# A change to a kernel

A Trainium2 kernel in raw Bass. Each change is traced through the code before it is run; then its result is given, and at the end why.

## The inputs

From the reference program:

~~~python
kernel_name = 'mk_perceiver_d1_seqx_r2_f409d2'
~~~

The reference program's inputs, by name, type and shape:

~~~text
x: float32 [32, 32, 1024]
ctx_2048: float32 [32, 257, 1024]
mask_BxS2_bk0: bool [32, 257]
L0_attn_Wq: float32 [1024, 1024]
L0_attn_Wk: float32 [1024, 1024]
L0_attn_Wv: float32 [1024, 1024]
L0_attn_Wo: float32 [1024, 1024]
L0_ffn_w_gate: float32 [4096, 1024]
L0_ffn_w_up: float32 [4096, 1024]
L0_ffn_w_down: float32 [1024, 4096]
~~~

## The kernel

This version passes the check below. Parts that the changes do not touch are left out, as marked.

~~~python
from contextlib import ExitStack
import concourse.bass as bass
from concourse import mybir
ALU = mybir.AluOpType
ACT = mybir.ActivationFunctionType
AX = mybir.AxisListType
F32 = mybir.dt.float32
F32R = mybir.dt.float32r
U8 = mybir.dt.uint8
P = 128
B, S, D, M = 32, 32, 1024, 257
MB = M // P * P
MT = MB // P
NT = B * S // P
BT = P // S
KD = D // P
HALF = 512
UNIT = 2048
H, DK = 16, 64
HG = 4
NG = H // HG
FT = HG * DK // P
DH = 4096
NC = DH // 256
SLOTS = 4
MC = MB + B
EXT = MB + P
PTW = MB + S
BIG = 1e30
CAUSAL_FILL = -3e38
EPS = 1e-5
CTX_UNITS = 2 * B
ATT_PAIRS = 4 * NG
CTX_USES = CTX_UNITS // SLOTS
ATT_USES = CTX_USES + ATT_PAIRS // SLOTS
FFN_SLOTS = 3
def build(nc, x_in, ctx_in, w_in, mask_in, ext_in, ext_t_in, out):
    stack = ExitStack()
    with stack:
        def sb(where, name, shape, dt=F32):
            return where.enter_context(nc.sbuf_tensor(name, shape, dt))
        def sem(name):
            return stack.enter_context(nc.semaphore(name))
        x = sb(stack, "x", [P, NT, D])
        raw = [sb(stack, f"raw{i}", [P, UNIT]) for i in range(SLOTS)]
# ... lines 46 to 59 left out
        cT_hi = [sb(a, f"cT_hi{i}", [P, 2, KD, MB], F32R) for i in range(2)]
        cT_lo = [sb(a, f"cT_lo{i}", [P, 2, KD, MB], F32R) for i in range(2)]
# ... lines 62 to 82 left out
        w_hi = [sb(stack, f"w_hi{i}", [P, UNIT], F32R) for i in range(2)]
        w_lo = [sb(stack, f"w_lo{i}", [P, UNIT], F32R) for i in range(2)]
# ... lines 85 to 105 left out
        ps = stack.enter_context(nc.psum_tensor("ps", [P, 8, HALF], F32))
# ... lines 107 to 110 left out
        split_done = [sem(f"split_done{i}") for i in range(SLOTS)]
        hi_done = sem("hi_done")
# ... lines 113 to 124 left out
        xt_psum = sem("xt_psum")
        xt_hi_done = sem("xt_hi_done")
        xt_ready = sem("xt_ready")
# ... lines 128 to 136 left out
        readout_free = sem("readout_free")
        q_done = sem("q_done")
# ... lines 139 to 154 left out
        wo_done = sem("wo_done")
        wo_free = sem("wo_free")
        gu_done = sem("gu_done")
# ... lines 158 to 162 left out
        down_added = sem("down_added")
        def sg(half):
            return xn[0][:, half * HALF:(half + 1) * HALF]
        def gf(half):
            return xn[1][:, half * HALF:(half + 1) * HALF]
        block = stack.enter_context(nc.Block())
        def turned_unit(t, b):
            if isinstance(t, int) and t == 0:
                return b, b, 0
            return (t * 8 + (b - 4), b, t * 2 - 1) if b < 2 else (t * 8 + (b - 2), b - 2, t * 2)
        def rows_unit(t, b):
            if isinstance(t, int) and t == NT - 1:
                return CTX_UNITS - 4 + b, b, CTX_USES - 1
            return (t * 8 + (6 + b), 2 + b, t * 2 + 1) if b < 2 else (t * 8 + (8 + b), b, t * 2 + 2)
        def scales_of(n, t):
            return (n - 1) * NT + max(t + 1, NT - 2 if n == 1 else 0)
        TURN_BANKS = {1: (0, 6, 4, 2, 6, 4, 6, 4), 2: (2, 2, 2, 2, 2, 2, 4, 2)}
        TURN_AFTER = {1: (None, None, None, None, 1, 2, 4, 5), 2: (None, 0, 1, 2, 3, 4, None, 5)}
        Q_BANKS = (0, 1, 4, 5)
        K_BANKS = (2, 3, 6, 7)
        TURNED_HEADS = slice(HG * DK, HG * DK + FT * P)
        @block.sync
        def _(sync):
            sync.dma_start(x[:, 0, :], x_in[:, 0, :]).then_inc(x_full[0], 16)
            for i in range(SLOTS):
                sync.dma_start(raw[i][:, :], ctx_in[i]).then_inc(raw_full[i], 16)
            with sync.Fori(1, CTX_USES) as u:
                for i in range(SLOTS):
                    sync.wait_ge(split_done[i], u)
                    sync.dma_start(raw[i][:, :], ctx_in[u * SLOTS + i]).then_inc(raw_full[i], 16)
            with sync.Fori(0, NG) as g:
                for i in range(SLOTS):
                    sync.wait_ge(split_done[i], g + CTX_USES)
                    sync.dma_start(raw[i][:, :], w_in[g * SLOTS + i]).then_inc(raw_full[i], 16)
            with sync.Fori(0, NC) as c:
                for i in range(FFN_SLOTS):
                    sync.wait_ge(split_done[i], c + ATT_USES)
                    sync.dma_start(raw[i][:, :], w_in[c * FFN_SLOTS + (ATT_PAIRS + i)])\
                        .then_inc(raw_full[i], 16)
            for t in range(NT):
                sync.wait_ge(down_added, 2 * NT * (NC - 1) + 2 * t + 2)
                sync.dma_start(out[t * P:(t + 1) * P, :], x[:, t, :]).then_inc(stored, 16)
            sync.wait_ge(stored, 16 * NT)
        @block.gpsimd
        def _(pool):
# ... lines 208 to 216 left out
            for b in range(BT):
                q = slice(b * S, (b + 1) * S)
                pool.wait_ge(const_done, 5 + b)
                pool.affine_select(out=causal[q, :], in_=causal[q, :], compare_op=ALU.is_ge,
                                   fill=CAUSAL_FILL, base=0, pattern=[[-1, S]],
                                   channel_multiplier=1).then_inc(const_done, 1)
            def lo(unit, dst, hi):
                n, slot, _ = unit
                pool.wait_ge(hi_done, n + 1)
                pool.tensor_tensor(dst, raw[slot][:, :], hi.bitcast(F32), ALU.subtract)\
                    .then_inc(split_done[slot], 1)
            def turned(t):
                lo(turned_unit(t, 3), flat(cT_lo[1][:, 1]), flat(cT_hi[1][:, 1]))
            def rows(t):
                lo(rows_unit(t, 3), flat(cN_lo[1][:, :, :]), flat(cN_hi[1][:, :, :]))
            def next_scale(t):
                pool.wait_ge(next_var_ready, t + 1)
                pool.tensor_tensor(rstd_next[:, :], var_next[:, :], minus_half[:, 0:1], ALU.pow)\
                    .then_inc(next_scale_ready, 1)
            def scales(n, t, tiles=1):
                part = slice(t + 1 - tiles, t + 1)
                count = (n - 1) * NT + t + 1
                pool.wait_ge(var_ready, count)
                pool.tensor_tensor(rstd[:, part, 0], mean_var[:, part, 1],
                                   minus_half[:, 0:tiles], ALU.pow).then_inc(pow_done, tiles)
                pool.wait_ge(pow_done, count)
                pool.tensor_tensor(shift[:, part, 0], mean_var[:, part, 0], rstd[:, part, 0], ALU.mult)\
                    .then_inc(mean_scaled, tiles)
                pool.wait_ge(mean_scaled, count)
                pool.tensor_scalar(shift[:, part, 0], shift[:, part, 0], -1.0, 1.0, ALU.mult, ALU.mult)\
                    .then_inc(scale_ready, tiles)
            pool.wait_ge(const_done, 5 + BT)
            next_scale(0)
            turned(0)
            next_scale(1)
            turned(1)
            next_scale(2)
            rows(0)
            with pool.Fori(2, NT - 1) as t:
                turned(t)
                next_scale(t + 1)
                rows(t - 1)
            turned(NT - 1)
            rows(NT - 2)
            scales(1, NT - 3, NT - 2)
            scales(1, NT - 2)
            def weights(slot, pair, wslot):
                pool.wait_ge(hi_done, pair + (CTX_UNITS + 1))
                pool.tensor_tensor(w_lo[wslot][:, :], raw[slot][:, :], w_hi[wslot][:, :].bitcast(F32),
                                   ALU.subtract).then_inc(split_done[slot], 1)
            weights(0, 0, 0)
            scales(1, NT - 1)
            pool.wait_ge(wo_free, 1)
            for i in range(2):
                pool.memset(att_z[i][:, :, :], 0.0).then_inc(z_zero, 1)
            with pool.Fori(0, NG - 1) as g:
                for i in range(SLOTS):
                    weights((i + 1) % SLOTS, g * SLOTS + (i + 1), (i + 1) % 2)
            for i in range(1, SLOTS):
                weights(i, (NG - 1) * SLOTS + i, i % 2)
            for t in range(4):
                scales(2, t)
            weights(0, ATT_PAIRS, 0)
            for t in range(4, NT):
                scales(2, t)
            for i in (1, 2, 3):
                weights(i % FFN_SLOTS, ATT_PAIRS + i, i % FFN_SLOTS)
            with pool.Fori(1, NC - 1) as c:
                for i in range(FFN_SLOTS):
                    k = (i + 1) % FFN_SLOTS
                    weights(k, c * FFN_SLOTS + (ATT_PAIRS + i + 1), k)
            for i in (1, 2):
                weights(i, (NC - 1) * FFN_SLOTS + ATT_PAIRS + i, i)
        @block.scalar
        def _(act):
            act.dma_start(xn[1][0:B, :], ext_in).then_inc(small_full[1], 16)
            act.dma_start(prob[:, 0:KD * B], ext_t_in).then_inc(small_full[2], 16)
            def hi(unit, dst):
                _, slot, use = unit
                act.wait_ge(raw_full[slot], (use + 1) * 16)
                act.activation(dst, raw[slot][:, :], ACT.Copy).then_inc(hi_done, 1)
            def turned(t, b):
                hi(turned_unit(t, b), flat(cT_hi[b // 2][:, b % 2]))
            def rows(t, b):
                hi(rows_unit(t, b), flat(cN_hi[b % 2][:, :, :]))
# ... lines 302 to 306 left out
            turned(0, 0)
            def tile(t, parity, first=False, last=False):
                if not last:
                    act.dma_start(x[:, t + 1, :], x_in[:, t + 1, :]).then_inc(x_full[1 - parity], 16)
                act.wait_ge(xt_psum, t + 1)
                act.activation(flat(xt_hi[:, :, :]), flat(ps[:, 0:2, :]), ACT.Copy).then_inc(xt_hi_done, 1)
                if first:
                    for b in range(1, BT):
# ... lines 315 to 346 left out
            tile(NT - 1, 1, last=True)
            def normalise(n, t):
                act.wait_ge(scale_ready, scales_of(n, t))
                if t > 1:
                    act.wait_ge(xt_psum, n * NT + t - 1)
                act.activation(xn[1][:, :], x[:, t, :], ACT.Identity, bias=shift[:, t, :],
                               scale=rstd[:, t, :]).then_inc(xn_odd_ready, 1)
# ... lines 354 to 357 left out
            def weights(slot, use, wslot):
                act.wait_ge(raw_full[slot], (use + 1) * 16)
                act.activation(w_hi[wslot][:, :], raw[slot][:, :], ACT.Copy).then_inc(hi_done, 1)
            def pair_split(g, n):
                weights(n % 4, g + (CTX_USES + n // 4), n % 2)
            act.wait_ge(scores_done, 2 * NT)
            def turned_hi(n, t):
                act.wait_ge(xt_psum, n * NT + t + 1)
                act.activation(xT_hi[:, :, t * P:(t + 1) * P], tile_psum(ps, TURN_BANKS[n][t]), ACT.Copy)\
                    .then_inc(xt_hi_done, 1)
# ... lines 368 to 373 left out
            def keep_queries(g, j):
                act.wait_ge(q_done, g * 4 + (j + 1))
                act.activation(qT[:, j % 2, (j // 2) * HALF:(j // 2 + 1) * HALF],
                               ps[:, Q_BANKS[j], :], ACT.Copy, scale=DK ** -0.5).then_inc(q_kept, 1)
            def group(g, last=False):
                def exps(st):
                    act.wait_ge(att_top_ready, g * 8 + (st + 1))
                    rowsof = flat3(att[st % 2])
                    for h in range(HG):
                        ins = act.activation(att_p[st % 2][:, h, :], rowsof[:, h * S:(h + 1) * S], ACT.Exp,
                                             bias=att_neg[st % 2][:, h:h + 1],
                                             accum_out=att_sum[st % 2][:, h:h + 1])
                    ins.then_inc(att_exp, 1)
                def keep_values(t):
                    act.wait_ge(v_done, g * 8 + (t + 1))
                    act.activation(v[:, t, :], ps[:, 5, 0:HG * DK], ACT.Copy).then_inc(v_kept, 1)
                keep_queries(g, 2)
                keep_queries(g, 3)
                pair_split(g, 2)
                act.wait_ge(k_done, g * 4 + 4)
                pair_split(g, 3)
                keep_values(0)
                for st in range(NT + 2):
                    if st >= 2:
                        act.wait_ge(oT_psum, g * 8 + (st - 1))
                        act.activation(flat(oT_hi[:, :, :]), ps[:, 4, TURNED_HEADS], ACT.Copy)\
                            .then_inc(oT_hi_done, 1)
                    if last and st >= 4:
                        turned_hi(2, st - 4)
                    if st < NT:
                        exps(st)
                    if st + 1 < NT:
                        keep_values(st + 1)
                    if st + 1 == NT - 1:
                        pair_split(g, 4)
                    if last and st % 2 == 0 and st >= 4:
                        normalise(2, st - 3)
                if not last:
                    keep_queries(g + 1, 0)
                    act.wait_ge(wo_done, (g + 1) * NT)
                    pair_split(g, 5)
                    keep_queries(g + 1, 1)
            keep_queries(0, 0)
            keep_queries(0, 1)
            with act.Fori(0, NG - 1) as g:
                group(g)
            group(NG - 1, last=True)
            turned_hi(2, NT - 2)
            normalise(2, NT - 1)
            turned_hi(2, NT - 1)
            act.wait_ge(wo_done, NG * NT)
            pair_split(NG - 1, 5)
            def chunk(c, first=False, last=False):
                for k in range(3):
                    if not (first and k == 0) and not (last and k == 2):
                        if k == 0:
                            act.wait_ge(gu_done, c * 4)
                        elif k == 2:
                            act.wait_ge(gu_done, c * 4 + 2)
                        elif not first:
                            act.wait_ge(down_done, c * 16)
                        nxt = (k + 1) % 3
                        weights(nxt, c + (ATT_USES + (k + 1) // 3), nxt)
                    if k < 2:
                        for half in range(2):
                            n = 2 * k + half
                            act.wait_ge(gu_done, c * 4 + (n + 1))
                            act.activation(sg(half), ps[:, 2 * n, :], ACT.Silu).then_inc(silu_done, 1)
                            act.wait_ge(h_done, c * 4 + (n + 1))
                            act.activation(h_hi[:, k, half * HALF:(half + 1) * HALF], gf(half), ACT.Copy)\
                                .then_inc(h_hi_done, 1)
            chunk(0, first=True)
            with act.Fori(1, NC - 1) as c:
                chunk(c)
            chunk(NC - 1, last=True)
        @block.tensor
        def _(pe):
            def three(dst, stat, moving, start, stop):
                pe.matmul(dst, stat[0], moving[0], start=start, stop=False)
                pe.matmul(dst, stat[0], moving[1], start=False, stop=False)
                return pe.matmul(dst, stat[1], moving[0], start=False, stop=stop)
            def unit_ready(unit):
                _, slot, use = unit
                pe.wait_ge(split_done[slot], use + 1)
            def turn(src, banks):
                for k in range(KD):
                    mm = pe.transpose(ps[:, banks + k // 4, (k % 4) * P:(k % 4 + 1) * P],
                                      src[:, k * P:(k + 1) * P], ident[:, :])
                mm.then_inc(xt_psum, 1)
            def readout(t, parity, batches):
                bank = (6, 2)[parity]
                for b in batches:
                    unit_ready(rows_unit(t, b))
                    for half in range(2):
                        for m in range(MT):
                            col = b * MB + m * P
                            mm = three(ps[:, bank + half, :],
                                       (pz_hi[:, col:col + P], pz_lo[:, col:col + P]),
                                       (cN_hi[b % 2][:, m, half * HALF:(half + 1) * HALF],
                                        cN_lo[b % 2][:, m, half * HALF:(half + 1) * HALF]),
                                       start=(b == 0 and m == 0), stop=False)
                    mm.then_inc(ctx_used, 1)
                if 3 in batches:
                    for half in range(2):
                        mm = three(ps[:, bank + half, :], (pe_hi[:, :], pe_lo[:, :]),
                                   (ext_hi[:, half * HALF:(half + 1) * HALF],
                                    ext_lo[:, half * HALF:(half + 1) * HALF]), start=False, stop=True)
                    mm.then_inc(readout_done, 1)
            def tile(t, parity, first=False):
                pe.wait_ge(xn_ready, t + 1)
                if not first:
                    pe.wait_ge(scores_read, t)
                turn(xn[0], 0)
                if not first:
                    pe.wait_ge(pt_ready, t)
                    pe.wait_ge(readout_free, t)
                    readout(t - 1, 1 - parity, (0, 1))
                pe.wait_ge(xt_ready, t + 1)
                if first:
                    pe.wait_ge(ext_done, 1)
# ... lines 494 to 498 left out
                for pair in range(2):
                    for b in (2 * pair, 2 * pair + 1):
                        unit_ready(turned_unit(t, b))
                    for k in range(KD):
                        mm = three(ps[:, pair, :].rearrange("p (b m) -> p b m", b=2),
                                   (xt_hi[:, k, :], xt_lo[:, k, :]),
                                   (cT_hi[pair][:, :, k, :], cT_lo[pair][:, :, k, :]),
                                   start=(k == 0), stop=(k == KD - 1))
                    mm.then_inc(scores_done, 1)
                if not first:
                    readout(t - 1, 1 - parity, (2, 3))
# ... lines 510 to 513 left out
            pe.wait_ge(const_done, 5)
            tile(0, 0, first=True)
            tile(1, 1)
            with pe.Fori(2, NT - 2, 2) as t:
# ... lines 518 to 520 left out
            tile(NT - 1, 1)
            def norm_tile(n, t):
                if t % 2:
                    pe.wait_ge(xn_odd_ready, (n - 1) * NT // 2 + t // 2 + 1)
                else:
                    pe.wait_ge(xn_ready, NT + (n - 1) * NT // 2 + t // 2 + 1)
                if TURN_AFTER[n][t] is not None:
                    pe.wait_ge(xt_ready, n * NT + TURN_AFTER[n][t] + 1)
                turn(xn[t % 2], TURN_BANKS[n][t])
            pe.wait_ge(pt_ready, NT)
            pe.wait_ge(readout_free, NT)
            readout(NT - 1, 1, (0, 1))
            pe.wait_ge(readout_free, NT + 1)
            for t in range(2):
                norm_tile(1, t)
            readout(NT - 1, 1, (2, 3))
            norm_tile(1, 2)
            pe.wait_ge(readout_free, NT + 2)
            norm_tile(1, 3)
            def stationary(slot, unit, k):
                at = (unit * KD + k) * P
                return w_hi[slot][:, at:at + P], w_lo[slot][:, at:at + P]
            def tokens(k, at, n):
                return xT_hi[:, k, at:at + n], xT_lo[:, k, at:at + n]
            def scores(g, st):
                for h in range(HG):
                    r = slice((h % 2) * DK, (h % 2 + 1) * DK)
                    mm = pe.matmul(ps[:, h % 2, (h // 2) * P:(h // 2 + 1) * P],
                                   qT[r, h // 2, st * P:(st + 1) * P],
                                   kT[r, h // 2, st * P:(st + 1) * P], start=True, stop=True)
                mm.then_inc(att_done, 1)
            def job(bank, pair, j, slices=range(KD)):
                for k in slices:
                    mm = three(ps[:, bank, :], stationary(pair % 2, j % 2, k),
                               tokens(k, (j // 2) * HALF, HALF), start=(k == 0), stop=(k == KD - 1))
                return mm
            def group(g, last=False):
                for j in (2, 3):
                    job(Q_BANKS[j], 0, j).then_inc(q_done, 1)
                pe.wait_ge(split_done[1], g + (CTX_USES + 1))
                for j in range(2 * FT):
                    if j == 2:
                        pe.wait_ge(wo_free, g * 8 + 1)
                    job(K_BANKS[j], 1, j).then_inc(k_done, 1)
                pe.wait_ge(split_done[2], g + (CTX_USES + 1))
                def values(t):
                    W = HG * DK
                    if t == 0:
                        pe.wait_ge(q_kept, g * 4 + 4)
                    else:
                        pe.wait_ge(v_kept, g * 8 + t)
                    for k in range(KD):
                        mm = three(ps[:, 5, 0:W], tokens(k, t * P, P),
                                   (w_hi[0][:, k * W:(k + 1) * W], w_lo[0][:, k * W:(k + 1) * W]),
                                   start=(k == 0), stop=(k == KD - 1))
                    mm.then_inc(v_done, 1)
                values(0)
                for st in range(NT + 2):
                    if st >= 2:
                        pe.wait_ge(o_ready, g * 8 + (st - 1))
                        for f in range(FT):
                            mm = pe.transpose(ps[:, 4, (FT + f) * P:(FT + f + 1) * P], o_sb[:, f * P:(f + 1) * P],
                                              ident[:, :])
                        mm.then_inc(oT_psum, 1)
                    if st == 0:
                        pe.wait_ge(k_kept, g * 4 + 4)
# ... lines 587 to 592 left out
                    if st == NT:
                        pe.wait_ge(split_done[0], g + (CTX_USES + 2))
                        if last:
                            pe.wait_ge(xt_ready, 2 * NT + 4)
                            job(0, 0, 0)
                        else:
                            job(Q_BANKS[0], 0, 0).then_inc(q_done, 1)
                    if st == NT + 1:
                        if last:
                            job(1, 0, 1, range(0, 3))
                        else:
                            job(Q_BANKS[1], 0, 1).then_inc(q_done, 1)
                    if 1 <= st <= NT:
                        pe.wait_ge(att_turned, g * 8 + st)
# ... lines 607 to 610 left out
                        for h in range(HG):
                            mm = pe.matmul(ps[:, 4, h * DK:(h + 1) * DK],
                                           att_z[(st - 1) % 2][:, (h % 2) * 2 + h // 2, :],
                                           v[:, st - 1, h * DK:(h + 1) * DK], start=True, stop=True)
                        mm.then_inc(pv_done, 1)
                    if st >= 2:
                        if st == 2:
                            pe.wait_ge(split_done[3], g + (CTX_USES + 1))
                        if st > NT:
                            pe.wait_ge(oT_ready, g * 8 + (st - 1))
                        pe.wait_ge(wo_free, g * 8 + (st - 1))
                        for f in range(FT):
                            for half in range(2):
                                at = f * D + half * HALF
                                mm = three(ps[:, 6 + half, :], (oT_hi[:, f, :], oT_lo[:, f, :]),
                                           (w_hi[1][:, at:at + HALF], w_lo[1][:, at:at + HALF]),
                                           start=(f == 0), stop=(f == FT - 1))
                        mm.then_inc(wo_done, 1)
                    if last and st >= 3:
                        norm_tile(2, st - 3)
            pe.wait_ge(split_done[0], CTX_USES + 1)
            pe.wait_ge(xt_ready, NT + 4)
            for j in range(2):
                job(Q_BANKS[j], 0, j).then_inc(q_done, 1)
                norm_tile(1, 4 + 2 * j)
                norm_tile(1, 5 + 2 * j)
            pe.wait_ge(xt_ready, 2 * NT)
            with pe.Fori(0, NG - 1) as g:
                group(g)
            group(NG - 1, last=True)
            job(1, 0, 1, range(3, KD)).then_inc(gu_done, 1)
            norm_tile(2, NT - 1)
            pe.wait_ge(xt_ready, 3 * NT)
            def chunk(c, first=False):
                for k in range(2):
                    pe.wait_ge(split_done[k], c + (ATT_USES + 1))
                    for half in range(2):
                        n = 2 * k + half
                        if not first:
                            pe.wait_ge(down_added, (c - 1) * 16 + (8 + 2 * n + 2))
                        if first and n == 0:
                            continue
                        for u in range(2):
                            mm = job(2 * n + u, k, 2 * half + u)
                        mm.then_inc(gu_done, 1)
                pe.wait_ge(split_done[2], c + (ATT_USES + 1))
                for i in range(2 * NT):
                    t, half = i // 2, i % 2
                    if i == 0:
                        pe.wait_ge(h_ready, c * 4 + 3)
                    if i == NT:
                        pe.wait_ge(h_ready, c * 4 + 4)
                    if i < 8:
                        pe.wait_ge(h_done, c * 4 + (i // 2 + 1))
                    else:
                        pe.wait_ge(down_added, c * 16 + (i - 7))
                    for k in range(2):
                        at = k * D + half * HALF
                        mm = three(ps[:, i % 8, :],
                                   (h_hi[:, k, t * P:(t + 1) * P], h_lo[:, k, t * P:(t + 1) * P]),
                                   (w_hi[2][:, at:at + HALF], w_lo[2][:, at:at + HALF]),
                                   start=(k == 0), stop=(k == 1))
                    mm.then_inc(down_done, 1)
            chunk(0, first=True)
            with pe.Fori(1, NC) as c:
                chunk(c)
        @block.vector
        def _(dve):
            own = [0, 0]
            class at:
                base = 0
            def mark(ins):
                own[0] += 1
                ins.then_inc(dve_own, 1)
            def settle():
                dve.wait_ge(dve_own, at.base + own[0])
            def lo(unit, dst, hi):
                n, slot, _ = unit
                dve.wait_ge(hi_done, n + 1)
                dve.tensor_tensor(dst, raw[slot][:, :], hi.bitcast(F32), ALU.subtract)\
                    .then_inc(split_done[slot], 1)
            def turned(t, b):
                lo(turned_unit(t, b), flat(cT_lo[b // 2][:, b % 2]), flat(cT_hi[b // 2][:, b % 2]))
            def rows(t, b):
                lo(rows_unit(t, b), flat(cN_lo[b % 2][:, :, :]), flat(cN_hi[b % 2][:, :, :]))
            def both_stats(dst, t):
                for half in range(2):
                    ins = dve.bn_stats(dst[:, half, :], x[:, t, half * HALF:(half + 1) * HALF])
                mark(ins)
            def tile_stats(t):
                both_stats(stats, t)
                settle()
                mark(dve.bn_aggr(mean_var[:, t, :], stats[:, :, :]))
                settle()
                dve.tensor_scalar(mean_var[:, t, 1:2], mean_var[:, t, 1:2], EPS, None, ALU.add)\
                    .then_inc(var_ready, 1)
            def next_normalise(t):
                dve.wait_ge(next_scale_ready, t + 1)
                dve.tensor_scalar(xn[0][:, :], x[:, t, :], mean_var_next[:, 0:1], rstd_next[:, :],
                                  ALU.subtract, ALU.mult).then_inc(xn_ready, 1)
            def normalise(n, t):
                dve.wait_ge(scale_ready, scales_of(n, t))
                dve.tensor_scalar(xn[0][:, :], x[:, t, :], mean_var[:, t, 0:1], rstd[:, t, :],
                                  ALU.subtract, ALU.mult).then_inc(xn_ready, 1)
            dve.wait_ge(x_full[0], 16)
            both_stats(stats_next, 0)
# ... lines 717 to 724 left out
            dve.tensor_tensor(extT[:, :, 1, :], prob[:, 0:KD * B].rearrange("p (k b) -> p k b", b=B),
                              extT[:, :, 0, :].bitcast(F32), ALU.subtract).then_inc(ext_done, 1)
            turned(0, 0)
            def add_readout(t, parity):
                dve.wait_ge(readout_done, t + 1)
                settle()
                for half in range(2):
                    part = x[:, t, half * HALF:(half + 1) * HALF]
                    ins = dve.scalar_tensor_tensor(out=part, in0=ps[:, (6, 2)[parity] + half, :],
                                                   scalar=inv_valid[parity][:, 0:1], in1=part,
                                                   op0=ALU.mult, op1=ALU.add)
                ins.then_inc(readout_free, 1)
            def tile(t, parity, early=False, first=False, last=False):
                dve.wait_ge(xt_hi_done, t + 1)
                dve.tensor_tensor(flat(xt_lo[:, :, :]), flat(ps[:, 0:2, :]),
                                  flat(xt_hi[:, :, :]).bitcast(F32), ALU.subtract).then_inc(xt_ready, 1)
                if first:
                    turned(0, 1)
                    turned(0, 2)
                    dve.wait_ge(small_full[0], 16)
                    dve.memset(inv_valid[1][:, :], 0.0).then_inc(readout_free, 2)
                if not first:
                    turned(t, 2)
# ... lines 748 to 759 left out
                if not early:
                    dve.wait_ge(readout_free, t + 1)
                if not last:
                    dve.tensor_scalar(var_next[:, :], mean_var_next[:, 1:2], EPS, None, ALU.add)\
# ... lines 764 to 787 left out
                dve.scalar_tensor_tensor(out=fill[:, MB:MC], in0=ps[:, 5, EXT + B:EXT + 2 * B],
                                         scalar=D ** -0.5, in1=fill[:, MB:MC], op0=ALU.mult,
                                         op1=ALU.add)
                dve.scalar_tensor_tensor(out=sc_sb[:, MB:MC], in0=ps[:, 5, EXT:EXT + B],
                                         scalar=D ** -0.5, in1=mask[:, t, MB:MC], op0=ALU.mult,
                                         op1=ALU.mult).then_inc(scores_read, 1)
                dve.wait_ge(scores_read, t + 1)
                settle()
                mark(dve.tensor_tensor(sc_sb[:, :], sc_sb[:, :], fill[:, :], ALU.add))
                settle()
                dve.tensor_reduce(neg_top[:, :], sc_sb[:, :], AX.X, ALU.max, negate=True)\
                    .then_inc(top_ready, 1)
                if not last:
                    turned(t + 1, 1)
                rows(t, 0)
                dve.wait_ge(exp_done, t + 1)
                mark(dve.reciprocal(inv[:, :], total[:, :]))
                settle()
                mark(dve.tensor_scalar(inv_valid[parity][:, :], inv[:, :], valid[:, t, :], None, ALU.mult))
                dve.wait_ge(pt_hi_done, t + 1)
                if first:
                    dve.wait_ge(const_done, 4)
                dve.tensor_tensor(blocks(pz_lo), turned_psum(ps), blocks(pz_hi).bitcast(F32), ALU.subtract)
                dve.tensor_tensor(pe_lo[:, :], ps[0:B, 5, MB:MB + P], pe_hi[:, :].bitcast(F32),
                                  ALU.subtract).then_inc(pt_ready, 1)
                rows(t, 1)
            tile(0, 0, early=True, first=True)
            tile(1, 1, early=True)
            start = own[0]
            with dve.Fori(2, NT - 2, 2) as t:
                at.base = (t - 2) * (TWO_TILE_MARKS // 2)
                for parity in range(2):
                    tile(t + parity, parity)
                assert own[0] - start == TWO_TILE_MARKS, own[0] - start
            at.base = TWO_TILE_MARKS * ((NT - 4) // 2 - 1)
            tile(NT - 2, 0)
            tile(NT - 1, 1, last=True)
            def turned_lo(n, t):
                dve.wait_ge(xt_hi_done, n * NT + t + 1)
                dve.tensor_tensor(xT_lo[:, :, t * P:(t + 1) * P], tile_psum(ps, TURN_BANKS[n][t]),
                                  xT_hi[:, :, t * P:(t + 1) * P].bitcast(F32), ALU.subtract)\
                    .then_inc(xt_ready, 1)
            settle()
            dve.tensor_scalar(mean_var[:, 0:NT - 2, 1], mean_var[:, 0:NT - 2, 1], EPS, None, ALU.add)\
                .then_inc(var_ready, NT - 2)
            add_readout(NT - 2, 0)
            dve.wait_ge(readout_free, NT + 1)
            tile_stats(NT - 2)
            normalise(1, 0)
            rows(NT - 1, 2)
            rows(NT - 1, 3)
            dve.wait_ge(xt_psum, NT + 1)
            normalise(1, 2)
            add_readout(NT - 1, 1)
            for t in range(3):
                turned_lo(1, t)
            dve.wait_ge(readout_free, NT + 2)
            dve.memset(inv_once[:, :], 0.0).then_inc(wo_free, 1)
            turned_lo(1, 3)
            tile_stats(NT - 1)
            for t in range(4, NT):
                if t % 2 == 0:
                    dve.wait_ge(xt_psum, NT + t - 1)
                    normalise(1, t)
                turned_lo(1, t)
            def group(g, last=False):
                for j in range(2 * FT):
                    dve.wait_ge(k_done, g * 4 + (j + 1))
                    dve.tensor_copy(kT[:, j % 2, (j // 2) * HALF:(j // 2 + 1) * HALF], ps[:, K_BANKS[j], :])\
                        .then_inc(k_kept, 1)
                for st in range(NT + 2):
                    two = st % 2
                    if st >= 2:
                        dve.wait_ge(oT_hi_done, g * 8 + (st - 1))
                        dve.tensor_tensor(flat(oT_lo[:, :, :]), ps[:, 4, TURNED_HEADS],
                                          flat(oT_hi[:, :, :]).bitcast(F32), ALU.subtract)\
                            .then_inc(oT_ready, 1)
                    if st < NT:
                        dve.wait_ge(att_done, g * 8 + (st + 1))
                        for b in range(BT):
                            q = slice(b * S, (b + 1) * S)
                            src = ps[q, 0:2, 0:2 * P].rearrange("p e (h k) -> p e h k", h=2)
                            ins = dve.tensor_tensor(
                                att[two][q, :, :, :], src[:, :, :, b * S:(b + 1) * S],
                                causal[q, :].unsqueeze(1).unsqueeze(1).broadcast_to([S, 2, 2, S]), ALU.add)
                        ins.then_inc(att_read, 1)
                        dve.wait_ge(att_read, g * 8 + (st + 1))
                        dve.tensor_reduce(att_neg[two][:, :],
                                          flat3(att[two]).rearrange("p (h k) -> p h k", h=HG), AX.X,
                                          ALU.max, negate=True).then_inc(att_top_ready, 1)
                    if last and st >= 4:
                        turned_lo(2, st - 4)
                    if st < NT:
                        dve.wait_ge(att_exp, g * 8 + (st + 1))
                        for b in range(BT):
                            q = slice(b * S, (b + 1) * S)
                            ins = dve.transpose(att_z[two][q, :, b * S:(b + 1) * S], att_p[two][q, :, :])
                        ins.then_inc(att_turned, 1)
                        mark(dve.reciprocal(att_inv[two][:, :], att_sum[two][:, :]))
                        settle()
                    if last and st % 2 and st >= 3:
                        if st > 3:
                            dve.wait_ge(xt_psum, 2 * NT + st - 4)
                        normalise(2, st - 3)
                    if 1 <= st <= NT:
                        dve.wait_ge(pv_done, g * 8 + st)
                        by = att_inv[(st - 1) % 2][:, :].rearrange("p (e h) -> p h e", e=2)
                        dve.tensor_tensor(o_sb[:, :].rearrange("p (h e d) -> p h e d", h=2, e=2),
                                          ps[:, 4, 0:HG * DK].rearrange("p (h e d) -> p h e d", h=2, e=2),
                                          by.unsqueeze(3).broadcast_to([P, 2, 2, DK]), ALU.mult)\
                            .then_inc(o_ready, 1)
                    if st >= 2:
                        dve.wait_ge(wo_done, g * 8 + (st - 1))
                        for half in range(2):
                            part = x[:, st - 2, half * HALF:(half + 1) * HALF]
                            ins = dve.tensor_tensor(part, ps[:, 6 + half, :], part, ALU.add)
                        ins.then_inc(wo_free, 1)
                        if last:
                            dve.wait_ge(wo_free, g * 8 + st)
                            tile_stats(st - 2)
            dve.wait_ge(z_zero, 2)
            dve.wait_ge(const_done, 5 + BT)
            start = own[0]
            base = at.base
            with dve.Fori(0, NG - 1) as g:
                at.base = g * GROUP_MARKS + base
                group(g)
                assert own[0] - start == GROUP_MARKS, own[0] - start
            at.base = base + GROUP_MARKS * (NG - 2)
            group(NG - 1, True)
            turned_lo(2, NT - 2)
            turned_lo(2, NT - 1)
            def chunk(c, first=False):
                for k in range(2):
                    for half in range(2):
                        n = 2 * k + half
                        cols = slice(half * HALF, (half + 1) * HALF)
                        dve.wait_ge(silu_done, c * 4 + (n + 1))
                        dve.tensor_tensor(gf(half), sg(half), ps[:, 2 * n + 1, :], ALU.mult)\
                            .then_inc(h_done, 1)
                        dve.wait_ge(h_hi_done, c * 4 + (n + 1))
                        dve.tensor_tensor(h_lo[:, k, cols], gf(half), h_hi[:, k, cols].bitcast(F32),
                                          ALU.subtract).then_inc(h_ready, 1)
                for i in range(2 * NT):
                    t, half = i // 2, i % 2
                    part = x[:, t, half * HALF:(half + 1) * HALF]
                    dve.wait_ge(down_done, c * 16 + (i + 1))
                    if not first:
                        dve.wait_ge(down_added, (c - 1) * 16 + (i + 1))
                    dve.tensor_tensor(part, ps[:, i % 8, :], part, ALU.add).then_inc(down_added, 1)
            chunk(0, first=True)
            with dve.Fori(1, NC) as c:
                chunk(c)
TWO_TILE_MARKS = 18
GROUP_MARKS = 8
def flat(ap):
    n = len(ap.shape)
    names = "abcd"[:n - 1]
    return ap if n == 2 else ap.rearrange(f"p {' '.join(names)} -> p ({' '.join(names)})")
def flat3(t):
    return t[:, :, :, :].rearrange("p a b c -> p (a b c)")
def tile_psum(ps, bank):
    return ps[:, bank:bank + 2, :].rearrange("p e (k n) -> p (e k) n", n=P)
def blocks(padded):
    return padded[:, :].rearrange("p (b r) -> p b r", b=BT)[:, :, 0:MB]\
        .rearrange("p b (m n) -> p b m n", n=P)[:, :, :, 0:S]
def turned_psum(ps):
    return ps[:, 5, 0:MB].rearrange("p (m b n) -> p b m n", m=MT, b=BT)
def kernel(x, ctx_2048, mask_BxS2_bk0, L0_attn_Wq, L0_attn_Wk, L0_attn_Wv, L0_attn_Wo,
# ... lines 957 to 962 left out
    turned = ctx[:, :MB].transpose(0, 2, 1).reshape(B, KD, P, MB).transpose(0, 2, 1, 3).reshape(B, P, UNIT)
# ... lines 964 to 973 left out
    def tiles_of(w, first, n):
        part = np.asarray(w)[first * P:(first + n) * P]
        return part.reshape(n, P, KD, P).transpose(3, 0, 2, 1).reshape(P, -1)
    def moving(w, first, n):
        part = np.asarray(w)[first * P:(first + n) * P]
        return part.reshape(n * P, KD, P).transpose(2, 1, 0).reshape(P, -1)
    def by_input(w, first, n):
        part = np.asarray(w)[:, first * P:(first + n) * P]
        return part.reshape(D, n, P).transpose(2, 1, 0).reshape(P, -1)
# ... lines 983 to 1003 left out
    args = [nc.dram_tensor(f"in_{n}", arr.shape, mybir.dt.from_np(arr.dtype), kind="ExternalInput").ap()
            for n, arr in arrays.items()]
    out = nc.dram_tensor("out", (B * S, D), F32, kind="ExternalOutput").ap()
# ... lines 1007 to 1010 left out
~~~

## The check

Each version is built for the chip and then run in the instruction-level simulator with its race detector on. The run must end, and the outputs must be finite and agree with the reference within bounds. A version can fail by a data race, a semaphore race, a deadlock, NaN or inf, wrong values, a read of memory that it has not written, or a refusal by the build. The simulator fills memory that was never written with NaN and refuses most reads of bytes that still belong to an earlier tile.

## Change 1, to the kernel above

~~~diff
--- before.py
+++ after.py
@@ -227,6 +227,8 @@
                     .then_inc(split_done[slot], 1)
             def turned(t):
                 lo(turned_unit(t, 3), flat(cT_lo[1][:, 1]), flat(cT_hi[1][:, 1]))
+            def turned_second(t):
+                lo(turned_unit(t, 1), flat(cT_lo[0][:, 1]), flat(cT_hi[0][:, 1]))
             def rows(t):
                 lo(rows_unit(t, 3), flat(cN_lo[1][:, :, :]), flat(cN_hi[1][:, :, :]))
             def next_scale(t):
@@ -249,13 +251,16 @@
             next_scale(0)
             turned(0)
             next_scale(1)
+            turned_second(1)
             turned(1)
             next_scale(2)
             rows(0)
+            turned_second(2)
             with pool.Fori(2, NT - 1) as t:
                 turned(t)
                 next_scale(t + 1)
                 rows(t - 1)
+                turned_second(t + 1)
             turned(NT - 1)
             rows(NT - 2)
             scales(1, NT - 3, NT - 2)
@@ -429,7 +434,7 @@
                         if k == 0:
                             act.wait_ge(gu_done, c * 4)
                         elif k == 2:
-                            act.wait_ge(gu_done, c * 4 + 2)
+                            act.wait_ge(gu_done, c * 4 + (3 if first else 2))
                         elif not first:
                             act.wait_ge(down_done, c * 16)
                         nxt = (k + 1) % 3
@@ -437,7 +442,7 @@
                     if k < 2:
                         for half in range(2):
                             n = 2 * k + half
-                            act.wait_ge(gu_done, c * 4 + (n + 1))
+                            act.wait_ge(gu_done, c * 4 + (3 if first and n == 1 else n + 1))
                             act.activation(sg(half), ps[:, 2 * n, :], ACT.Silu).then_inc(silu_done, 1)
                             act.wait_ge(h_done, c * 4 + (n + 1))
                             act.activation(h_hi[:, k, half * HALF:(half + 1) * HALF], gf(half), ACT.Copy)\
@@ -530,9 +535,9 @@
             pe.wait_ge(pt_ready, NT)
             pe.wait_ge(readout_free, NT)
             readout(NT - 1, 1, (0, 1))
+            norm_tile(1, 0)
             pe.wait_ge(readout_free, NT + 1)
-            for t in range(2):
-                norm_tile(1, t)
+            norm_tile(1, 1)
             readout(NT - 1, 1, (2, 3))
             norm_tile(1, 2)
             pe.wait_ge(readout_free, NT + 2)
@@ -549,10 +554,10 @@
                                    qT[r, h // 2, st * P:(st + 1) * P],
                                    kT[r, h // 2, st * P:(st + 1) * P], start=True, stop=True)
                 mm.then_inc(att_done, 1)
-            def job(bank, pair, j, slices=range(KD)):
+            def job(bank, pair, j, slices=range(KD), at=0, n=HALF):
                 for k in slices:
-                    mm = three(ps[:, bank, :], stationary(pair % 2, j % 2, k),
-                               tokens(k, (j // 2) * HALF, HALF), start=(k == 0), stop=(k == KD - 1))
+                    mm = three(ps[:, bank, at:at + n], stationary(pair % 2, j % 2, k),
+                               tokens(k, (j // 2) * HALF + at, n), start=(k == 0), stop=(k == KD - 1))
                 return mm
             def group(g, last=False):
                 for j in (2, 3):
@@ -629,30 +634,29 @@
                     if last and st >= 3:
                         norm_tile(2, st - 3)
             pe.wait_ge(split_done[0], CTX_USES + 1)
+            pe.wait_ge(xt_ready, NT + 2)
+            job(Q_BANKS[0], 0, 0, at=0, n=2 * P)
             pe.wait_ge(xt_ready, NT + 4)
-            for j in range(2):
-                job(Q_BANKS[j], 0, j).then_inc(q_done, 1)
-                norm_tile(1, 4 + 2 * j)
-                norm_tile(1, 5 + 2 * j)
+            job(Q_BANKS[0], 0, 0, at=2 * P, n=2 * P).then_inc(q_done, 1)
+            norm_tile(1, 4)
+            norm_tile(1, 5)
+            job(Q_BANKS[1], 0, 1, range(0, 3))
+            norm_tile(1, 6)
+            norm_tile(1, 7)
+            job(Q_BANKS[1], 0, 1, range(3, KD)).then_inc(q_done, 1)
             pe.wait_ge(xt_ready, 2 * NT)
             with pe.Fori(0, NG - 1) as g:
                 group(g)
             group(NG - 1, last=True)
             job(1, 0, 1, range(3, KD)).then_inc(gu_done, 1)
-            norm_tile(2, NT - 1)
-            pe.wait_ge(xt_ready, 3 * NT)
-            def chunk(c, first=False):
-                for k in range(2):
-                    pe.wait_ge(split_done[k], c + (ATT_USES + 1))
-                    for half in range(2):
-                        n = 2 * k + half
-                        if not first:
-                            pe.wait_ge(down_added, (c - 1) * 16 + (8 + 2 * n + 2))
-                        if first and n == 0:
-                            continue
-                        for u in range(2):
-                            mm = job(2 * n + u, k, 2 * half + u)
-                        mm.then_inc(gu_done, 1)
+            def gate_up(c, k, half, first=False):
+                n = 2 * k + half
+                if not first:
+                    pe.wait_ge(down_added, (c - 1) * 16 + (8 + 2 * n + 2))
+                for u in range(2):
+                    mm = job(2 * n + u, k, 2 * half + u)
+                mm.then_inc(gu_done, 1)
+            def down(c):
                 pe.wait_ge(split_done[2], c + (ATT_USES + 1))
                 for i in range(2 * NT):
                     t, half = i // 2, i % 2
@@ -671,9 +675,21 @@
                                    (w_hi[2][:, at:at + HALF], w_lo[2][:, at:at + HALF]),
                                    start=(k == 0), stop=(k == 1))
                     mm.then_inc(down_done, 1)
-            chunk(0, first=True)
+            pe.wait_ge(split_done[1], ATT_USES + 1)
+            pe.wait_ge(xt_ready, 3 * NT - 1)
+            job(4, 1, 0)
+            norm_tile(2, NT - 1)
+            job(5, 1, 1).then_inc(gu_done, 1)
+            pe.wait_ge(xt_ready, 3 * NT)
+            for k in range(2):
+                gate_up(0, k, 1, first=True)
+            down(0)
             with pe.Fori(1, NC) as c:
-                chunk(c)
+                for k in range(2):
+                    pe.wait_ge(split_done[k], c + (ATT_USES + 1))
+                    for half in range(2):
+                        gate_up(c, k, half)
+                down(c)
         @block.vector
         def _(dve):
             own = [0, 0]
@@ -797,8 +813,6 @@
                 settle()
                 dve.tensor_reduce(neg_top[:, :], sc_sb[:, :], AX.X, ALU.max, negate=True)\
                     .then_inc(top_ready, 1)
-                if not last:
-                    turned(t + 1, 1)
                 rows(t, 0)
                 dve.wait_ge(exp_done, t + 1)
                 mark(dve.reciprocal(inv[:, :], total[:, :]))
@@ -831,11 +845,11 @@
             dve.tensor_scalar(mean_var[:, 0:NT - 2, 1], mean_var[:, 0:NT - 2, 1], EPS, None, ALU.add)\
                 .then_inc(var_ready, NT - 2)
             add_readout(NT - 2, 0)
-            dve.wait_ge(readout_free, NT + 1)
-            tile_stats(NT - 2)
             normalise(1, 0)
             rows(NT - 1, 2)
             rows(NT - 1, 3)
+            dve.wait_ge(readout_free, NT + 1)
+            tile_stats(NT - 2)
             dve.wait_ge(xt_psum, NT + 1)
             normalise(1, 2)
             add_readout(NT - 1, 1)
@@ -845,11 +859,14 @@
             dve.memset(inv_once[:, :], 0.0).then_inc(wo_free, 1)
             turned_lo(1, 3)
             tile_stats(NT - 1)
-            for t in range(4, NT):
-                if t % 2 == 0:
-                    dve.wait_ge(xt_psum, NT + t - 1)
-                    normalise(1, t)
-                turned_lo(1, t)
+            for t in (4, 6):
+                dve.wait_ge(xt_psum, NT + t - 1)
+                normalise(1, t)
+                if t == 6:
+                    turned_lo(1, 4)
+                    turned_lo(1, 5)
+            turned_lo(1, 6)
+            turned_lo(1, 7)
             def group(g, last=False):
                 for j in range(2 * FT):
                     dve.wait_ge(k_done, g * 4 + (j + 1))
~~~

### Trace

**1. The hunks in order.**
- Pool: new `turned_second(t)` writes `cT_lo[0][:, 1]` from `raw[1]` and `cT_hi[0][:, 1]`, incrementing `split_done[1]`. It is called for tiles 1 and 2, then `t + 1` in the loop.
- Activation `chunk`: in the first chunk, the `gu_done` thresholds for k=2 and n=1 become 3.
- PE: `norm_tile(1, 0)` moves ahead of the wait `readout_free >= NT + 1`.
- PE: `job` gains `at` and `n`; the first query job is cut by columns and the second by k, with `norm_tile(1, 4..7)` placed between.
- PE: `chunk` becomes `gate_up` and `down`. The first chunk issues n=2 (banks 4, 5) early, around `norm_tile(2, NT - 1)`, behind a wait on `split_done[1]`.
- Vector: `turned(t + 1, 1)` is removed, `tile_stats(NT - 2)` moves later, and `normalise(1, 6)` moves ahead of `turned_lo(1, 4)`.

**2. Do the counts of `split_done[1]` still hold?** `turned_unit(t,1)` is unit 8t-3, slot 1, use 2t-1; `turned_unit(t,3)` is unit 8t+1, slot 1, use 2t. Vector does use 0. Pool then does 1 and 2 (tile 1), 3 (tile 2's second), and in the loop t=2: use 4, then 5; t=4: 8, then 9; t=6: 12, then 13. After the loop, `turned(7)` does 14, and Vector's `rows(7,1)` does 15. The removed Vector calls ran for t=0..6, seven in all, and seven Pool calls replace them. The total is 16 = `CTX_USES`. Each use needs a reload that `sync.wait_ge(split_done[i], u)` orders after the previous one, so the change of incrementing engine lets no count arrive early.

**3. Can Pool stall or overwrite?** Its waits on `hi_done` ask for units 3, 5, 9, 11, 13, 17, 19, 21, ... 53, 57, 59, which rise. `next_scale(t + 1)` still follows `turned(t)`; the added wait for unit 8t+5 comes before one for 8t+9 that was already next on that queue. For the old contents of `cT_lo[0][:, 1]`, the line `pool.wait_ge(hi_done, n + 1)` puts the write behind Activation's overwrite of `cT_hi[0][:, 1]`, which the same score matmuls read. Activation's own wait before that overwrite is in the partly omitted `tile`, so this part stays unseen. The operands are SBUF, legal for GpSimd.

**4. Does removing the Vector call lose a wait?** It loses `hi_done >= 8t+6`. The next call, `rows(t, 0)`, waits for 8t+7 on the same rising count. No `mark` was in it, so `TWO_TILE_MARKS` stays 18.

**5. `norm_tile(1, 0)` early.** It writes banks 0 and 1. Vector's `pt_ready` of tile 7 comes after `scores_read`, and PE waits `pt_ready >= 8`. Its input needs `xn_ready >= 9`, from `normalise(1, 0)`, now ahead of `tile_stats(6)`; that needs `scale_ready >= 6`, supplied by `scales(1, NT - 3, NT - 2)`. `norm_tile(1, 1)` uses banks 6 and 7 and remains behind `readout_free >= 9`. `tile_stats(6)` also keeps its wait of 9. No new hazard shows.

**6. Split query jobs.** `job(Q_BANKS[0], 0, 0, at=0, n=2 * P)` reads tokens 0..255 after `xt_ready >= 10`, so `turned_lo(1, 0)` and `turned_lo(1, 1)` have finished, reading bank 0 included. The second half reads 256..511 after 12. Does its `start` destroy the first half? The Trainium skill's PSUM page says the first-matmul flag clears the written bits of the bank and not its data; the first half has finished accumulating, so it survives. The second query job uses bank 1 with `start` only at k=0 and `stop` at k=7; turns between go to banks 6, 7 and 4, 5.

**7. The reordered Vector loop.** `normalise(1, 6)` waits `xt_psum >= 13`, met by `norm_tile(1, 4)`, the thirteenth turn. That turn needs `xt_ready >= 10` and `xn_ready >= 11`, both earlier. `norm_tile(1, 6)` needs `xt_ready >= 13`, from `turned_lo(1, 4)`, and `norm_tile(1, 7)` needs 14, from `turned_lo(1, 5)`. Neither waits back on tile 6. No cycle here on the printed lines.

**8. Activation's `gu_done` thresholds.** The new first-chunk order is n=0 (1), n=2 (2), n=1 (3), n=3 (4). Activation waits 1, 3, 3, 4. The k=2 wait of 3 guards overwriting `w_hi[0]`, last read by n=1. These agree.

**9. What does the new wait before `norm_tile(2, NT - 1)` need?** PE now runs:
`pe.wait_ge(split_done[1], ATT_USES + 1)`, then `job(4, 1, 0)`, then `norm_tile(2, NT - 1)`.
`ATT_USES` is 16 + 16/4 = 20, so the wait is for 21. The context gives 16 increments and the attention pairs in slot 1 (1, 5, 9, 13) give 4. The twenty-first is Pool's `weights(1, ATT_PAIRS + 1, 1)`, pair 17, which waits `hi_done >= 17 + 65 = 82`.

**10. Who supplies `hi_done` = 82?** The context units give 64; pairs 0..16 bring it to 81. Pair 17 is `pair_split(NG - 1, 5)`: g=3, 3*4+5 = 17, slot 1. On Activation the untouched order is:
`turned_hi(2, NT - 2)`, `normalise(2, NT - 1)`, `turned_hi(2, NT - 1)`, `act.wait_ge(wo_done, NG * NT)`, `pair_split(NG - 1, 5)`.

**11. Can Activation get there?** `turned_hi(2, 7)` does `act.wait_ge(xt_psum, n * NT + t + 1)`, that is 24. Turns give 8 in the context phase, 8 for norm 1, and in the last group `norm_tile(2, st - 3)` for st=3..9 gives tiles 0..6, reaching 23. The twenty-fourth is `norm_tile(2, 7)`, which stands on PE behind the wait of step 9.
The cycle is: PE waits for Pool's split of pair 17; Pool waits for Activation's hi of pair 17; Activation waits for `xt_psum` 24; only PE's later turn increments it. The Trainium skill's overview gives each engine its own instruction stream with its own program counter, so a later instruction cannot pass an unmet wait on its stream. Before the change, `norm_tile(2, NT - 1)` preceded the wait on `split_done`, and no cycle existed.

**12. Could an omitted line break the cycle?** An extra `hi_done` increment would shift the counts: groups split pairs n=2..5, covering 2..17, leaving pairs 0 and 1 for the omitted lines. No spare increment fits. The omitted turns likewise fit the 8 + 8 + 8 count exactly.

**13. The remaining first-chunk accesses.** `job(4, 1, 0)` waits `xt_ready >= 23`, so banks 4 and 5, holding the turned tile 6, have been read. Operands and banks are sound, but PE never gets there.

**14. Weighing.** The cycle in steps 9 to 11 holds on every schedule and lies on the only path to the feed-forward part. The Pool move's omitted ordering is at most a possible concern. The forecast is a deadlock among PE, Pool and Activation at the start of the first feed-forward chunk.

Verdict before the run: it deadlocks (chance of passing: 3 in 100).

### Result

The version deadlocked.

~~~text
DeadlockException: Deadlock detected!
simulate(): machine quiescent with 21 timeline(s) still parked — deadlock:
  core 0 I-3427: parked on SemWait { wait: SyncWait { sync_type: semaphore, id: 111, ant_name: Some("split_done1"), wait_mode: sem_ge_imm, wait_value: Some(21), wait_reg: None }, receive_overhead_ns: 12 }
  core 0 I-376: parked on SemWait { wait: SyncWait { sync_type: semaphore, id: 114, ant_name: Some("hi_done"), wait_mode: sem_ge_imm, wait_value: Some(82), wait_reg: None }, receive_overhead_ns: 35 }
  core 0 I-5079: parked on SemWait { wait: SyncWait { sync_type: semaphore, id: 128, ant_name: Some("xt_hi_done"), wait_mode: sem_ge_imm, wait_value: Some(24), wait_reg: None }, receive_overhead_ns: 7 }
[cut]
~~~

## Trying a fix

Steps 9 to 11 found this cycle: `split_done1` 21 is PE's wait, `hi_done` 82 Pool's; `xt_hi_done` 24 is Vector's `turned_lo(2, NT - 1)`, behind Activation. The list is cut. Activation must split pair 17 before awaiting turn 24; this keeps PE's early jobs.

~~~diff
--- before.py
+++ after.py
@@ -426,7 +426,7 @@
             turned_hi(2, NT - 2)
             normalise(2, NT - 1)
-            turned_hi(2, NT - 1)
             act.wait_ge(wo_done, NG * NT)
             pair_split(NG - 1, 5)
+            turned_hi(2, NT - 1)
             def chunk(c, first=False, last=False):
                 for k in range(3):
~~~

PE reaches `wo_done` 32 in the last group, before its wait for `split_done[1]`, so pair 17 can be split and `norm_tile(2, NT - 1)` follows. The `wo_done` wait still guards `w_hi[1]`, and `turned_hi(2, NT - 1)` still precedes Activation's first chunk. All counts stay. The remaining risk is a hazard in the first chunk, which never ran, or one that rests on left-out lines; neither shows in the printed code. Chance of passing: 89 in 100.

The patched version passed the check.

The pass confirms the cycle as the fault. The patch cures it, though it was not run on a chip. It gives up only making the copy for turn 24 before the split, which PE's hoisted wait already ruled out. PE could instead take `norm_tile(2, NT - 1)` first, at the price of the early `job(4, 1, 0)`. "`split_done1` 21 is PE's wait": Sync waits for 21 too, with `c` = 1; the instruction numbers point to PE. "The first chunk, which never ran" is too broad: PE had issued its first gate and up jobs (n = 0, `gu_done` 1) before the parked wait, and only the rest of that chunk had not run.

## Why change 1 failed

The rule comes from the code and from the Trainium skill's overview (one instruction stream per engine): an increment queued behind an unmet wait cannot satisfy that wait. Before the change, the same Activation order was protected because `norm_tile(2, NT - 1)` preceded PE's wait.

A chip would hang too: the skill's debugging page names unsatisfiable semaphore waits as a cause.

The trace in hindsight. The forecast was right, and steps 9 to 11 decided it.

Step 12 inferred from the totals that pairs 0 and 1 lie in left-out lines; the parked waits fit that count. Step 3 left Activation's wait before overwriting `cT_hi[0][:, 1]` open, because it is in the partly omitted `tile`. The patched version keeps the Pool move and passed the check, which settles the doubt for the checker only.

To carry over. When work on one engine is hoisted above an existing instruction, follow the hoisted wait through every producing queue, and check that none of them first waits for an increment from the instruction now placed below it.
